# A change to a kernel

A Trainium2 kernel in raw Bass. Each change is traced through the code before it is run; then its result is given, and at the end why.

## The inputs

From the reference program:

~~~python
kernel_name = 'mk_adaln_attn_ffn_d2_seqx_r8_88fc5b'
~~~

The reference program's inputs, by name, type and shape:

~~~text
x: float32 [32, 32, 128]
itok_B_0_8: int32 [32]
itok_B_2_61: int32 [32]
itok_B_0_2: int32 [32]
L0_cond_W1: float32 [10, 128, 32]
L0_cond_b1: float32 [10, 32]
L0_cond_W2: float32 [10, 32, 128]
L0_cond_b2: float32 [10, 128]
L0_cond_gamma: float32 [10, 128]
L0_cond_beta: float32 [10, 128]
L0_attn_Wq: float32 [128, 128]
L0_attn_bq: float32 [128]
L0_attn_Wk: float32 [128, 128]
L0_attn_bk: float32 [128]
L0_attn_Wv: float32 [128, 128]
L0_attn_bv: float32 [128]
L0_attn_Wo: float32 [128, 128]
L0_attn_bo: float32 [128]
L0_cond2_weight: float32 [64, 128, 128]
L0_cond2_bias: float32 [64, 128]
L0_ffn_W1: float32 [128, 512]
L0_ffn_b1: float32 [512]
L0_ffn_A1: float32 [3, 128, 8]
L0_ffn_B1: float32 [3, 8, 512]
L0_ffn_R1: float32 [128, 3]
L0_ffn_W2: float32 [512, 128]
L0_ffn_b2: float32 [128]
L0_ffn_A2: float32 [3, 512, 8]
L0_ffn_B2: float32 [3, 8, 128]
L0_ffn_R2: float32 [512, 3]
L1_cond_expert_wi: float32 [4, 128, 512]
L1_cond_expert_wo: float32 [4, 512, 128]
L1_cond_share_wi: float32 [3, 128, 512]
L1_cond_share_wo: float32 [3, 512, 128]
L1_cond_gate_vecs: float32 [3, 4]
L1_cond_gate_w1: float32 [512, 128]
L1_cond_gate_w2: float32 [128, 4]
L1_attn_Wq: float32 [8, 128, 128]
L1_attn_bq: float32 [8, 128]
L1_attn_Wk: float32 [8, 128, 128]
L1_attn_bk: float32 [8, 128]
L1_attn_Wv: float32 [8, 128, 128]
L1_attn_bv: float32 [8, 128]
L1_attn_Wo: float32 [8, 128, 128]
L1_attn_bo: float32 [8, 128]
L1_attn_ln1_s: float32 [8, 128]
L1_attn_ln1_b: float32 [8, 128]
L1_attn_W1: float32 [8, 128, 512]
L1_attn_b1: float32 [8, 512]
L1_attn_W2: float32 [8, 512, 128]
L1_attn_b2: float32 [8, 128]
L1_attn_ln2_s: float32 [8, 128]
L1_attn_ln2_b: float32 [8, 128]
L1_cond2_wi: float32 [5, 128, 512]
L1_cond2_wo: float32 [5, 512, 128]
L1_cond2_swi: float32 [2, 128, 512]
L1_cond2_swo: float32 [2, 512, 128]
L1_cond2_g1: float32 [384, 128]
L1_cond2_g2: float32 [128, 3]
L1_ffn_q_node_w: float32 [15, 128]
L1_ffn_q_node_b: float32 [15]
L1_ffn_q_w1: float32 [16, 128, 64]
L1_ffn_q_b1: float32 [16, 64]
L1_ffn_q_w2: float32 [16, 64, 128]
L1_ffn_q_b2: float32 [16, 128]
L1_ffn_k_node_w: float32 [15, 128]
L1_ffn_k_node_b: float32 [15]
L1_ffn_k_w1: float32 [16, 128, 64]
L1_ffn_k_b1: float32 [16, 64]
L1_ffn_k_w2: float32 [16, 64, 128]
L1_ffn_k_b2: float32 [16, 128]
L1_ffn_v_node_w: float32 [15, 128]
L1_ffn_v_node_b: float32 [15]
L1_ffn_v_w1: float32 [16, 128, 64]
L1_ffn_v_b1: float32 [16, 64]
L1_ffn_v_w2: float32 [16, 64, 128]
L1_ffn_v_b2: float32 [16, 128]
~~~

## The kernel

This version passes the check below. Parts that the changes do not touch are left out, as marked.

~~~python
from contextlib import ExitStack
import numpy as np
import concourse.bass as bass
from concourse import mybir
F32 = mybir.dt.float32
BF16 = mybir.dt.bfloat16
F32R = mybir.dt.float32r
I32 = mybir.dt.int32
ALU = mybir.AluOpType
ACT = mybir.ActivationFunctionType
AX_X = mybir.AxisListType.X
P = 128
B, S, D = 32, 32, 128
HALVES = (0, 1)
HB = B // 2
HT = HB * S
TILES = HT // P
# ... lines 18 to 20 left out
HEADS, HD = 16, 8
QUAD = 32
HPQ = QUAD // HD
HG = HEADS // HPQ
# ... lines 25 to 27 left out
FF = 512
FC = FF // P
ME, MR = 3, 8
MER = ME * MR
L1E, L1S = 4, 3
TYPES = 3
L2S = 2
LAYERS = 8
TREES, LEAVES, LEAFW = 3, 16, 64
# ... lines 37 to 43 left out
R_LEAF = LV * LAYERS
R_ADAPT = 0
# ... lines 46 to 51 left out
K_IDENT, K_ROPEQ, K_ROPEK, K_VMASK = 32, 32 + P, 32 + 2 * P, 32 + 3 * P
# ... lines 53 to 83 left out
    def step(self, ins):
        ins.then_inc(self.sem, 1)
        self.n += 1
    def sync(self):
        self.eng.wait_ge(self.sem, self.n if self.base is None else self.base + self.n)
    def link(self, ins):
        self.step(ins)
        self.sync()
# ... lines 92 to 98 left out
def network(nc, I, konst, out):
    ctx = ExitStack()
    with ctx:
        def sb(name, shape, dt=F32):
            return ctx.enter_context(nc.sbuf_tensor(name, shape, dt))
        kc = sb("kc", [P, K_END])
        ident, rope_q, rope_k = (kc[:, k:k + P] for k in (K_IDENT, K_ROPEQ, K_ROPEK))
# ... lines 106 to 119 left out
        type_mask = sb("type_mask", [P, TYPES, B])
# ... lines 121 to 126 left out
        rope_bias = sb("rope_bias", [P, 2])
        key_bias = sb("key_bias", [P, HG])
        token_bias = sb("token_bias", [1, D])
# ... lines 130 to 137 stand in the diff
        gate1 = sb("gate1", [P, L1S + 1, D])
        gate2 = sb("gate2", [P, L1S + 1])
        gate1b = sb("gate1b", [P, L2S + 1, D])
        gate2b = sb("gate2b", [P, L2S + 1])
        gvec = sb("gvec", [TYPES, 3, L1E])
        gred = sb("gred", [TYPES, 4])
        type_coef = sb("type_coef", [P, L1E, B])
# ... lines 145 to 155 left out
        cf = sb("cf", [P, 2, HT])
# ... lines 157 to 160 left out
        rv = sb("rv", [P, 2, TILES])
        rstd = sb("rstd", [P, 2, TILES])
# ... lines 163 to 178 stand in the diff
        selt = sb("selt", [TREES * QUAD, 2, HT])
        selb = sb("selb", [TREES * QUAD, 2, HT], BF16)
        with ExitStack() as once:
# ... lines 182 to 187 left out
            arena = sb_once("arena", [P, NE1, 2, FF])
            Z = [sb_once(f"z{h}", [P, 16, HT]) for h in HALVES]
# ... lines 190 to 194 left out
        arena_r = sb("arena_r", [P, NE1, 2, FF], F32R)
        Z_R = []
# ... lines 197 to 202 stand in the diff
        row_parts = Z[1][0:1, 8:14, :].bitcast(BF16).rearrange("p a n -> p (a n)")
        gwide = Z[0][0:TYPES, 11, :].rearrange("p (e n) -> p e n", e=L1E)
        ps = [ctx.enter_context(nc.psum_tensor(f"ps{h}", [P, BANKS, HT], F32)) for h in HALVES]
# ... lines 206 to 209 left out
        S_ = Sems()
        names = """ld_rb p_rb p_own ld_const ld_ids ld_x ld_rows0 ld_rows ld_a1 ld_a ld_b ld_cat ld_c ld_d ld_gv ld_e ld_f0 ld_f1 ld_g ld_h st_out
            dve k_mem p_mm p_mmc p_keyb p_hot
# ... lines 213 to 223 stand in the diff
        block = ctx.enter_context(nc.Block())
        def w_tree(t):
            w = tree_v[:, :] if t == 2 else big[:, t * 2 * LFC * P:(t + 1) * 2 * LFC * P]
            return w.rearrange("p (a c n) -> p a c n", a=2, c=LFC)
        def tok(h, i):
            return slice(i * P, (i + 1) * P)
        def z(h, n, k=1):
            return Z[h][:, n, :] if k == 1 else Z[h][:, n:n + k, :]
        def by_batch(ap):
            return ap.rearrange("p (b s) -> p b s", s=S)
        def row_part(n):
            return row_parts[:, n * 2 * LAYERS * D:(n + 1) * 2 * LAYERS * D]
        def spread(ap, n):
            return ap.unsqueeze(len(ap.shape)).to_broadcast([*ap.shape, n])
# ... lines 238 to 241 left out
        def norm_count(l, h, n):
            first = isinstance(l, int) and l == 0
            last = isinstance(l, int) and l == LAYERS - 1
# ... lines 245 to 265 left out
        def _(sp):
            def load(dst, src, sem):
                sp.dma_start(dst, src).then_inc(S_[sem], 16)
            def row(name):
                return I[name].rearrange("(a n) -> a n", a=1)
# ... lines 271 to 304 left out
            sp.wait_ge(S_["p_rb"], 5)
            for part in range(3):
                load(bias3[part:part + 1, :, :].rearrange("p l d -> p (l d)"), row_part(part), "ld_rb")
            sp.wait_ge(S_["ld_ids"], 48)
# ... lines 309 to 313 left out
            load(gvec[:, 0, :], I["L1_cond_gate_vecs"], "ld_gv")
            for e in range(ME):
                load(ar1[:, e * MR:(e + 1) * MR], I["L0_ffn_A1"][e], "ld_d")
# ... lines 317 to 326 stand in the diff
                load(arena[:, at:at + n, 0, :], I[wi][0:n].rearrange("e d f -> d e f"), sem)
# ... lines 328 to 335 stand in the diff
                one = bass.ds(l, 1)
                for n, q in enumerate("qkvo"):
                    load(wl[s][:, n * D:(n + 1) * D].rearrange("p (a n) -> p a n", a=1),
# ... lines 339 to 347 left out
            sp.wait_ge(S_["ld_rb"], 16 * 5)
            sp.wait_ge(S_["p_mmc"], PREP["cols"])
# ... lines 350 to 353 left out
            sp.wait_ge(S_["dve"], 2)
# ... lines 355 to 358 left out
            sp.wait_ge(S_["c_mm"], 2)
            for t, q in enumerate("qkv"):
                load(w_tree(t)[:, 0].rearrange("p c (a n) -> p (c a) n", a=P // LEAFW),
# ... lines 362 to 369 stand in the diff
                    load_layer(it * 2 + (2 + s), s)
            for h in HALVES:
                sp.wait_ge(S_["h_fin"], h + 1)
                sp.dma_start(out.rearrange("b s d -> (b s) d").rearrange("(n p) d -> p n d", p=P)
                             [:, h * TILES:(h + 1) * TILES, :], yt[:, h]).then_inc(S_["st_out"], 16)
            sp.wait_ge(S_["st_out"], 32)
        @block.gpsimd
        def _(pool):
            nc.gpsimd.memset(filler[:, :], 0.0).then_inc(S_["k_mem"], 1)
            nc.gpsimd.memset(rows0[:, :], 0.0).then_inc(S_["k_mem"], 1)
# ... lines 380 to 389 stand in the diff
                                        ).then_inc(S_["rstd"], 1)
            for h in HALVES:
                root(h + 1, h)
            for n in range(2 * NG):
# ... lines 394 to 399 left out
                nc.gpsimd.tensor_copy(z(h, g % 3).rearrange("p (b j s) -> p b j s", b=GB, j=HPQ),
                                      src.unsqueeze(2).to_broadcast([P, GB, HPQ, S])).then_inc(S_["b_rep"], 1)
            own = Chain(pool, S_["p_own"])
            def split(whole, part, sem):
                own.link(nc.gpsimd.tensor_copy(part(0), whole))
                nc.gpsimd.tensor_tensor(part(1), whole, part(0), ALU.subtract).then_inc(S_[sem], 1)
            def split_weights(k, ffns):
                for f in ffns:
                    if f >= 2:
# ... lines 409 to 414 stand in the diff
                for h, m, n in ((1, l, 0), (0, l, 1), (0, l + 1, 0), (1, l, 1)):
                    root(norm_count(m, h, n) + 2, h)
# ... lines 417 to 421 left out
            last = LAYERS - 1
            for h, n in ((1, 0), (0, 1)):
                root(norm_count(last, h, n) + 2, h)
            pool.wait_ge(S_["ld_g"], 16 * (4 + L2S + TYPES))
# ... lines 426 to 431 left out
            for h in HALVES:
                pool.wait_ge(S_["g_out"], h + 1)
                split(cf[:, h], lambda part: (xn_r, xf_r)[part][:, h], "h_xl")
        @block.scalar
        def _(act):
            def copy(dst, src, sem):
                nc.scalar.activation(dst, src, ACT.Copy).then_inc(S_[sem], 1)
# ... lines 439 to 445 left out
            for c in range(LCH):
                m = min(P, LANGS * ADIM - c * P)
                for h in HALVES:
                    act.wait_ge(S_["a_hid"], 2 * c + h + 1)
                    nc.scalar.activation(z(h, c)[0:m, :], ps[h][0:m, c, :], ACT.Relu,
                                         bias=cols0[0:m, R_ADAPT + c:R_ADAPT + c + 1]).then_inc(S_["a_relu"], 1)
# ... lines 452 to 466 left out
            for n in range(2 * NG):
# ... lines 468 to 474 left out
                nc.scalar.activation(z(h, 4 + g), z(h, 4 + g), ACT.Exp).then_inc(S_["b_exp"], 1)
            for h in HALVES:
                act.wait_ge(S_["b_ctx"], h + 1)
                linear(z(h, 0), ps[h][:, 1, :], cols0[:, R_L0V:R_L0V + 1]).then_inc(S_["b_ctxc"], 1)
# ... lines 479 to 499 stand in the diff
            for h in HALVES:
# ... lines 501 to 528 stand in the diff
            def feature_maps(l, h, s):
                nc.scalar.preload_act_table_set("natural_log_exp_and_others")
                for bank, bias, dst, sem in ((2, V_BK, 6, "f_k"), (0, V_BQ, 4, "f_q")):
                    act.wait_ge(S_[sem], l * 2 + (h + 1))
                    nc.scalar.activation(z(h, dst), ps[h][:, bank, :], ACT.Exp, bias=col(bias, s)).then_inc(S_["f_exp"], 1)
# ... lines 534 to 536 left out
            def ratio(l, h):
# ... lines 538 to 541 left out
                nc.scalar.activation(z(h, 10), z(h, 10), ACT.Exp, scale=-1.0).then_inc(S_["f_ratio"], 1)
# ... lines 543 to 545 left out
            def affine(l, h, s):
                act.wait_ge(S_["f_tr"], norm_count(l, h, 0))
                linear(cf[:, h], ps[h][:, 1, :], col(V_B1, s), col(V_S1, s)).then_inc(S_["f_x"], 1)
            def gelu_h(l, h, s, chunks):
                for c in chunks:
                    act.wait_ge(S_["f_w1"], l * (2 * FC) + (h * FC + c + 1))
                    nc.scalar.activation(z(h, c), ps[h][:, FFN_BANK[c], :], ACT.Gelu_apprx_tanh,
                                         bias=col(V_FF + c, s)).then_inc(S_["f_h"], 1)
# ... lines 554 to 579 left out
            last = LAYERS - 1
            segment(last, 1, 1, last, 0, 1)
# ... lines 582 to 588 stand in the diff
            experts("g", L2S + TYPES, L2S)
            act.wait_ge(S_["p_mm"], PREP["node"])
            copy(node_t[:, :], ps[1][:, 1, 0:TREES * LEAVES], "p_mmc")
# ... lines 592 to 598 left out
            for n in range(TREES * LFC):
                t, c = divmod(n, LFC)
                for h in HALVES:
# ... lines 602 to 604 left out
                    nc.scalar.activation(z(h, 4 + n % 3), ps[h][:, n % 2, :], ACT.Relu,
                                         bias=cols[:, R_LEAF + n:R_LEAF + n + 1]).then_inc(S_["h_relu"], 1)
# ... lines 607 to 611 left out
            for h in HALVES:
                act.wait_ge(S_["h_sub"], h + 1)
                nc.scalar.activation(z(h, 3)[:, 0:HT // 4], z(h, 3)[:, 0:HT // 4], ACT.Exp,
                                     scale=float(1.0 / np.sqrt(D))).then_inc(S_["h_exp"], 1)
        @block.vector
        def _(dve):
# ... lines 618 to 713 left out
            def residual(h, src, old, new, sem):
                V.tensor_tensor(new[:, h].rearrange("p i d -> p (i d)"), src, old[:, h].rearrange("p i d -> p (i d)"),
                                ALU.add).then_inc(S_[sem], 1)
            for h in HALVES:
                dve.wait_ge(S_["b_out"], h + 1)
                residual(h, ps[h][:, 2, :], xt[0], xt[1], "b_res")
            for h in HALVES:
# ... lines 721 to 733 stand in the diff
                    own.link(V.scalar_tensor_tensor(logit[:, h], logit[:, h], 1.0 / MR,
# ... lines 735 to 748 stand in the diff
                                            ALU.mult, ALU.mult))
            V.tensor_copy(gwide[:, :, :], spread(gvec[:, 2, :], P)).then_inc(S_["p_gw"], 1)
            mixture(1)
            for h in HALVES:
                dve.wait_ge(S_["d_out"], h + 1)
                residual(h, ps[h][:, 1, :], xt[1], xt[0], "d_res")
            def x_rest(k, copied, bank):
# ... lines 756 to 822 stand in the diff
                ksum, kv = small[:, h, 0:HB], small[:, h, HB:2 * HB]
                dve.wait_ge(S_["f_exp"], l * 4 + (2 * h + 1))
                own.link(V.tensor_scalar(z(h, 6), z(h, 6), 1.0, 1.0, ALU.min, ALU.subtract))
# ... lines 826 to 843 left out
            def values(l, h):
                dve.wait_ge(S_["f_ratio"], l * 2 + (h + 1))
                V.scalar_tensor_tensor(by_batch(z(h, 12)), by_batch(z(h, 10)), 1.0, spread(small2[:, h, 2 * HB:3 * HB], S),
                                       ALU.subtract, ALU.mult).then_inc(S_["f_u"], 1)
# ... lines 848 to 873 left out
            lead = own.n
# ... lines 875 to 882 left out
            last = LAYERS - 1
# ... lines 884 to 886 left out
            norm_scale(last, 1, 1)
            affine(last, 1, 1)
            for h in HALVES:
# ... lines 890 to 897 stand in the diff
                sc = ps[h][:, 0, 0:TILES * 64].rearrange("p (i k) -> p i k", i=TILES)[:, :, 0:TREES * LEAVES]
                d = dec[:, h]
                own.link(V.tensor_scalar(d.rearrange("p (i t) k -> p i (t k)", i=TILES), sc, 0.0, None, ALU.is_ge))
# ... lines 901 to 903 left out
                at, new, first = 0, 2, 1
                while first < NODES:
                    k = first + 1
                    src = r[:, :, at:at + k]
                    if 2 * k == LEAVES:
                        dst = sel[:, h].rearrange("p i t k -> p (i t) k")[:, :, 0:LEAVES]
                    else:
                        dst = r[:, :, new:new + 2 * k]
# ... lines 912 to 918 left out
                    at, new, first = new, new + 2 * k, first + k
            for h in HALVES:
                dve.wait_ge(S_["h_stc"], h + 1)
                V.tensor_copy(selb[:, h], selt[:, h]).then_inc(S_["h_stb"], 1)
            for n in range(TREES * LFC):
                t, c = divmod(n, LFC)
                for h in HALVES:
                    dve.wait_ge(S_["h_lbc"], 2 * t + h + 1)
                    dve.wait_ge(S_["h_relu"], 2 * n + h + 1)
                    V.scalar_tensor_tensor(z(h, 8 + n % 3), z(h, 12 + t), kc[:, K_LEAF + c:K_LEAF + c + 1], z(h, 4 + n % 3),
                                           ALU.is_equal, ALU.mult).then_inc(S_["h_mask"], 1)
# ... lines 930 to 954 left out
        def _(pe):
            T = nc.tensor
            def turn(dst, srcs, sem, n=P, m=P):
                for i, s in enumerate(srcs):
                    ins = T.transpose(dst[:, i * P:(i + 1) * P], s, ident)
                ins.then_inc(S_[sem], 1)
            def keep_warm(n, bank):
                for _ in range(n):
                    T.matmul(bank, filler[:, :].to_broadcast([P, P]), filler[:, :].to_broadcast([P, HT]), start=True, stop=True)
# ... lines 964 to 1038 left out
            def context(n):
# ... lines 1040 to 1042 left out
                for b in range(GB):
                    for q in range(HG):
                        r = slice(q * QUAD, (q + 1) * QUAD)
                        at = (b * HG + q) * S
# ... lines 1047 to 1058 left out
            for h in HALVES:
                pe.wait_ge(S_["b_ctxc"], h + 1)
                for i in range(TILES):
                    dst = ps[h][:, 2, tok(h, i)]
# ... lines 1063 to 1070 left out
            for h in HALVES:
                pe.wait_ge(S_["b_xf"], h + 1)
                for b in range(HB):
# ... lines 1074 to 1156 stand in the diff
                        pe.wait_ge(S_[k + "_w"], f + 1)
                    for h in HALVES:
                        if n == 0:
# ... lines 1160 to 1166 left out
                def output(n):
                    f, c = items[n]
# ... lines 1169 to 1178 stand in the diff
                        if c == FC - 1:
                            ins.then_inc(S_[k + "_acc"], 1)
# ... lines 1181 to 1201 stand in the diff
                turn(ps[h][:, 3, :], [cf[:, h][:, tok(h, i)] for i in range(TILES)], "f_ft")
            def project(l, h, s, n):
# ... lines 1204 to 1224 left out
            def ffn_in(l, h, s, chunks):
                for c in chunks:
                    if c == 3:
                        pe.wait_ge(S_["f_h"], l * (2 * FC) + (h * FC + 1))
# ... lines 1229 to 1283 left out
            last = LAYERS - 1
# ... lines 1285 to 1294 left out
            turns_back(last, 1, 1)
            for h in HALVES:
# ... lines 1297 to 1305 stand in the diff
            keep_warm(8, ps[0][:, 1, :])
            for h in HALVES:
                pe.wait_ge(S_["g_out"], h + 1)
                for i in range(TILES):
                    dst = ps[h][:, 0, i * 64:i * 64 + TREES * LEAVES]
# ... lines 1311 to 1338 left out
            def leaf_output(n):
                t, c = divmod(n, LFC)
                r = slice(t * QUAD, t * QUAD + LEAVES)
                for h in HALVES:
                    bank = ps[h][:, 2 + t % 2, :]
# ... lines 1344 to 1399 left out
~~~

## The check

Each version is built for the chip and then run in the instruction-level simulator with its race detector on. The run must end, and the outputs must be finite and agree with the reference within bounds. A version can fail by a data race, a semaphore race, a deadlock, NaN or inf, wrong values, a read of memory that it has not written, or a refusal by the build. The simulator fills memory that was never written with NaN and refuses most reads of bytes that still belong to an earlier tile. The race detector takes semaphore waits and drains, with what follows from them, as order. Queue order serves between TensorE's matmuls and transposes, except in the row-tile case below; on another engine it does not order a compute instruction's write after an earlier compute instruction's read, whatever the distance. It also counts as data races, when nothing orders them, two engines on one PSUM bank and 32-partition quadrant, reads included; two matmuls from different row tiles of one tiling mode into one bank and quadrant; and two Pool instructions in which different Q7 cores both read or both write the same 16 partitions, the cores being counted from each operand's start partition. A wait on an engine's compute instruction covers its earlier compute instructions. Most reads of SBUF or PSUM bytes last written under another tensor's name are refused, padding included.

## Change 1, to the kernel above

~~~diff
--- before.py
+++ after.py
@@ -130,8 +130,7 @@
         cat_bias = sb("cat_bias", [CATS, D])
         ar1 = sb("ar1", [P, MER + ME])
         ar2 = sb("ar2", [P, FC, MER + ME])
-        b1aug = sb("b1aug", [MER + 1, FF])
-        b2aug = sb("b2aug", [MER + 1, D])
+        lora_r = sb("lora_r", [3 * QUAD, FF + D], F32R)
         w1f = sb("w1f", [P, FF])
         w2f = sb("w2f", [P, FC, D])
         NE1 = L1S + L1E
@@ -163,16 +162,11 @@
         small = sb("small", [P, 2, 64])
         small2 = sb("small2", [P, 2, 64])
         logit = sb("logit", [P, 2, TILES, ME])
-        zg = sb("zg", [P, 2, TILES, QUAD])
-        zgt = sb("zgt", [QUAD, 2, HT])
-        gx = sb("gx", [P, B])
-        gh = sb("gh", [P, FC * B])
-        gy = sb("gy", [P, B])
-        grel = sb("grel", [P, B])
-        gate2w = sb("gate2w", [P, 4, P])
-        gsm = sb("gsm", [P, 3, B])
-        gexp = sb("gexp", [P, 4, B])
-        gcol = sb("gcol", [P, 4, B])
+        zgt = sb("zgt", [3 * QUAD, 2, HT], F32R)
+        gsm = sb("gsm", [HB, 2, 16])
+        gwb = sb("gwb", [HB, 2, 4, P])
+        gcol = sb("gcol", [P, 2, 4, HB])
+        grel = sb("grel", [P, 2, HB])
         dec = sb("dec", [P, 2, TILES * TREES, LEAVES])
         reach = sb("reach", [P, 2, TILES * TREES, 16])
         sel = sb("sel", [P, 2, TILES, TREES, QUAD])
@@ -197,6 +191,8 @@
         for h in HALVES:
             sb(f"z_low{h}", [P, 4, HT])
             Z_R.append(sb(f"zr{h}", [P, 12, HT], F32R))
+        lora = selt[:, :, :].rearrange("p h n -> p (h n)")[:, 0:FF + D]
+        zg = [Z[h][:, 10, 0:TILES * P].rearrange("p (i r k) -> p i r k", i=TILES, r=P // QUAD) for h in HALVES]
         lang_tok = Z[0][0:16, 14:16, :].rearrange("p a (b s) -> p (a b) s", s=S)
         w_nat = Z[1][:, 14, :].rearrange("p (n d) -> p n d", n=4)
         row_bias = Z[1][0:1, 4:8, :].rearrange("p a n -> p (a n)")
@@ -213,11 +209,11 @@
             p_gw
             x_tr x_f a_hid a_relu a_mask a_out a_tr a_cond var rstd xn
             b_qk b_k b_rep b_qe b_vr b_vx b_sc b_sub b_exp b_pt b_ctx b_ctxc b_out b_res b_tr b_xf
-            c_mm c_out d_r1 d_z d_e d_zt d_ztc d_hid d_relu d_r2 d_out d_res d_tr d_xf
-            e_xl e_w e_hid e_hi e_lo e_acc e_accc e_accd e_gx e_p1 e_p1c e_p2 e_p2c e_sum e_g1 e_g1c e_g2 e_gw e_gl e_ge e_out
+            c_mm c_out d_r1 d_z d_e d_zi d_w d_zt d_ztc d_zl d_hid d_relu d_r2 d_out d_res d_tr d_xf
+            e_xl e_w e_hid e_hi e_lo e_acc e_accc e_accd e_sum e_g1 e_g1c e_g2 e_ge e_gw e_gb e_gbc e_out
             f_q f_k f_v f_vb f_exp f_ln f_den f_ratio f_u f_o f_og f_tr f_x f_y f_ft f_w1 f_h f_w2 f_w2g
             g_res g_tr g_xf
-            g_xl g_w g_hid g_hi g_lo g_acc g_accc g_accd g_gx g_p1 g_p1c g_p2 g_p2c g_sum g_g1 g_g1c g_g2 g_gw g_gl g_ge g_out
+            g_xl g_w g_hid g_hi g_lo g_acc g_accc g_accd g_sum g_g1 g_g1c g_g2 g_ge g_gw g_gb g_gbc g_out
             h_w h_xl h_sc h_sel h_st h_stc h_stb h_lb h_lbc h_hid h_relu h_mask h_acc h_accc h_s h_sub h_exp h_pt h_o h_fin"""
         for n in names.split():
             S_[n]
@@ -317,10 +313,12 @@
                 load(ar2[:, :, e * MR:(e + 1) * MR], I["L0_ffn_A2"][e].rearrange("(c p) r -> p c r", p=P), "ld_d")
             load(ar1[:, MER:MER + ME], I["L0_ffn_R1"], "ld_d")
             load(ar2[:, :, MER:MER + ME], I["L0_ffn_R2"].rearrange("(c p) e -> p c e", p=P), "ld_d")
-            load(b1aug[0:MER, :], I["L0_ffn_B1"].rearrange("e r n -> (e r) n"), "ld_d")
-            load(b1aug[MER:MER + 1, :], row("L0_ffn_b1"), "ld_d")
-            load(b2aug[0:MER, :], I["L0_ffn_B2"].rearrange("e r n -> (e r) n"), "ld_d")
-            load(b2aug[MER:MER + 1, :], row("L0_ffn_b2"), "ld_d")
+            sp.wait_ge(S_["k_mem"], 7)
+            for r in range(0, 3 * QUAD, QUAD):
+                load(lora[r:r + MER, 0:FF], I["L0_ffn_B1"].rearrange("e r n -> (e r) n"), "ld_d")
+                load(lora[r + MER:r + MER + 1, 0:FF], row("L0_ffn_b1"), "ld_d")
+                load(lora[r:r + MER, FF:], I["L0_ffn_B2"].rearrange("e r n -> (e r) n"), "ld_d")
+                load(lora[r + MER:r + MER + 1, FF:], row("L0_ffn_b2"), "ld_d")
             load(w1f[:, :], I["L0_ffn_W1"], "ld_d")
             load(w2f[:, :, :], I["L0_ffn_W2"].rearrange("(c p) n -> p c n", p=P), "ld_d")
             def load_ffns(wi, wo, n, at, sem):
@@ -328,8 +326,8 @@
                 for e in range(n):
                     load(arena[:, at + e, 1, :].rearrange("p (c n) -> p c n", c=FC),
                          I[wo][e].rearrange("(c p) n -> p c n", p=P), sem)
-            load_ffns("L1_cond_expert_wi", "L1_cond_expert_wo", L1E, 0, "ld_e")
-            load_ffns("L1_cond_share_wi", "L1_cond_share_wo", L1S, L1E, "ld_e")
+            load_ffns("L1_cond_share_wi", "L1_cond_share_wo", L1S, 0, "ld_e")
+            load_ffns("L1_cond_expert_wi", "L1_cond_expert_wo", L1E, L1S, "ld_e")
             load(gate1[:, :, :], I["L1_cond_gate_w1"].rearrange("(c p) n -> p c n", p=P), "ld_e")
             load(gate2[:, :], I["L1_cond_gate_w2"], "ld_e")
             def load_layer(l, s):
@@ -362,8 +360,8 @@
                      I[f"L1_ffn_{q}_w1"].rearrange("l d n -> d l n"), "ld_h")
                 load(w_tree(t)[:, 1], I[f"L1_ffn_{q}_w2"].rearrange("(c a) n d -> (a n) c d", a=P // LEAFW), "ld_h")
             sp.wait_ge(S_["e_acc"], 2 * NE1)
-            load_ffns("L1_cond2_wi", "L1_cond2_wo", TYPES, 0, "ld_g")
-            load_ffns("L1_cond2_swi", "L1_cond2_swo", L2S, TYPES, "ld_g")
+            load_ffns("L1_cond2_swi", "L1_cond2_swo", L2S, 0, "ld_g")
+            load_ffns("L1_cond2_wi", "L1_cond2_wo", TYPES, L2S, "ld_g")
             with sp.Fori(0, LAYERS // 2 - 1) as it:
                 for s in range(2):
                     sp.wait_ge(S_["f_y"], it * 4 + (2 * s + 2))
@@ -380,10 +378,9 @@
             nc.gpsimd.memset(rows[:, :], 0.0).then_inc(S_["k_mem"], 1)
             nc.gpsimd.memset(ones[:, :], 1.0).then_inc(S_["k_mem"], 1)
             nc.gpsimd.memset(minus_half[:, :], -0.5).then_inc(S_["k_mem"], 1)
-            nc.gpsimd.memset(zg[:, :, :, :], 0.0).then_inc(S_["k_mem"], 1)
             nc.gpsimd.memset(ones3[:, :], 1.0).then_inc(S_["k_mem"], 1)
+            nc.gpsimd.memset(lora[:, :], 0.0).then_inc(S_["k_mem"], 1)
             pool.wait_ge(S_["k_mem"], 7)
-            nc.gpsimd.memset(zg[:, :, :, MER:MER + 1], 1.0).then_inc(S_["k_mem"], 1)
             def root(n, half):
                 pool.wait_ge(S_["var"], n)
                 nc.gpsimd.tensor_tensor(rstd[:, half, :], rv[:, half, :], minus_half[:, :], ALU.pow
@@ -409,6 +406,14 @@
                         pool.wait_ge(S_[k + "_acc"], 2 * (f - 1))
                     split(arena[:, f].rearrange("p a n -> p (a n)"), lambda part: w_part(f, part), k + "_w")
             pool.wait_ge(S_["b_ctx"], 2)
+            for h in HALVES:
+                own.link(nc.gpsimd.memset(zg[h], 0.0))
+                nc.gpsimd.memset(zg[h][:, :, 0:3, MER:MER + 1], 1.0).then_inc(S_["d_zi"], 1)
+            pool.wait_ge(S_["ld_d"], 16 * (2 * ME + 16))
+            own.link(nc.gpsimd.tensor_copy(lora_r[:, :], lora[:, :]))
+            low = slice(2 * QUAD, 3 * QUAD)
+            nc.gpsimd.tensor_tensor(lora_r[low, :], lora[low, :], lora_r[low, :], ALU.subtract).then_inc(S_["d_w"], 1)
+            pool.wait_ge(S_["d_w"], 1)
             pool.wait_ge(S_["ld_e"], 16 * (4 + L1S + L1E))
             split_weights("e", range(NE1))
             def layer(l):
@@ -479,21 +484,21 @@
             for h in HALVES:
                 act.wait_ge(S_["b_tr"], h + 1)
                 copy(xf[:, h], ps[h][:, 3, :], "b_xf")
-            def mixture(r):
-                for h in HALVES:
-                    act.wait_ge(S_["d_z"], 2 * (2 * r + h) + 1)
-                    nc.scalar.activation(logit[:, h], logit[:, h], ACT.Exp).then_inc(S_["d_e"], 1)
-                for h in HALVES:
-                    act.wait_ge(S_["d_zt"], 2 * r + h + 1)
-                    copy(zgt[:, h], ps[h][0:QUAD, 3, :], "d_ztc")
-            mixture(0)
             act.wait_ge(S_["p_gw"], 1)
             nc.scalar.activation(gvec[:, 1, :], gvec[:, 1, :], ACT.Exp, scale=10.0,
                                  accum_out=gred[:, 1:2]).then_inc(S_["p_gw"], 1)
-            for c in range(FC):
-                for h in HALVES:
-                    act.wait_ge(S_["d_hid"], 2 * c + h + 1)
-                    nc.scalar.activation(z(h, c), ps[h][:, c % 3, :], ACT.Relu).then_inc(S_["d_relu"], 1)
+            def mixture(r):
+                for h in HALVES:
+                    act.wait_ge(S_["d_z"], 4 * r + h + 1)
+                    nc.scalar.activation(logit[:, h], logit[:, h], ACT.Exp).then_inc(S_["d_e"], 1)
+                for h in HALVES:
+                    act.wait_ge(S_["d_zt"], 2 * r + h + 1)
+                    copy(zgt[:, h], ps[h][0:3 * QUAD, 3, :], "d_ztc")
+            mixture(0)
+            for h in HALVES:
+                for c in range(FC):
+                    act.wait_ge(S_["d_hid"], h * FC + c + 1)
+                    nc.scalar.activation(z(h, c), ps[h][:, c, :], ACT.Relu).then_inc(S_["d_relu"], 1)
             mixture(1)
             act.wait_ge(S_["p_mm"], PREP["coef"])
             copy(type_coef[:, :, :].rearrange("p e b -> p (e b)"), ps[0][:, 2, 0:L1E * B], "p_mmc")
@@ -501,28 +506,25 @@
                 act.wait_ge(S_["d_tr"], h + 1)
                 copy(x_part(h, 0), ps[h][:, 3, :], "d_xf")
             def experts(k, n_ffns, shares):
-                lead, last = n_ffns - shares, n_ffns - 1
                 for n, (f, c) in enumerate(ffn_items(n_ffns)):
-                    if (f, c) == (last, 2):
-                        act.wait_ge(S_[k + "_g1"], 1)
-                        nc.scalar.activation(grel[:, :], ps[0][:, 3, 0:B], ACT.Relu).then_inc(S_[k + "_g1c"], 1)
                     for h in HALVES:
                         act.wait_ge(S_[k + "_hid"], 2 * n + h + 1)
                         nc.scalar.activation(hidden_part(h, n, 0), ps[h][:, n % 2, :], ACT.Relu).then_inc(S_[k + "_hi"], 1)
-                    if n == 1:
-                        act.wait_ge(S_[k + "_p1"], 1)
-                        nc.scalar.activation(gh[:, :], ps[0][:, 3, 0:FC * B], ACT.Relu).then_inc(S_[k + "_p1c"], 1)
-                    if n == 3:
-                        act.wait_ge(S_[k + "_p2"], 1)
-                        copy(gy[:, :], ps[0][:, 3, FC * B - B:FC * B], k + "_p2c")
-                    if (f, c) == (last, 2):
-                        act.wait_ge(S_[k + "_gl"], 1)
-                        nc.scalar.activation(gexp[:, 0:shares + 1, :], gexp[:, 0:shares + 1, :], ACT.Exp
-                                             ).then_inc(S_[k + "_ge"], 1)
-                    if c == 0 and f > lead:
+                    if c == 0 and 0 < f <= shares:
                         for h in HALVES:
                             act.wait_ge(S_[k + "_acc"], 2 * (f - 1) + h + 1)
-                            copy(z(h, f - 1 - lead), ps[h][:, 2 + (f - 1) % 2, :], k + "_accc")
+                            copy(z(h, f - 1), ps[h][:, 2 + (f - 1) % 2, :], k + "_accc")
+                for h in HALVES:
+                    act.wait_ge(S_[k + "_g1"], h + 1)
+                    nc.scalar.activation(grel[:, h], ps[h][:, 0, 0:HB], ACT.Relu).then_inc(S_[k + "_g1c"], 1)
+                for h in HALVES:
+                    act.wait_ge(S_[k + "_g2"], 2 * h + 2)
+                    nc.scalar.activation(gsm[:, h, 4:5 + shares], ps[h][0:HB, 1, 0:shares + 1], ACT.Exp,
+                                         bias=gsm[:, h, 8:9], accum_out=gsm[:, h, 9:10]).then_inc(S_[k + "_ge"], 1)
+                for h in HALVES:
+                    act.wait_ge(S_[k + "_gb"], h + 1)
+                    copy(gcol[:, h, 0:shares + 1, :].rearrange("p a b -> p (a b)"),
+                         ps[h][:, 2, 0:(shares + 1) * HB], k + "_gbc")
             experts("e", NE1, L1S)
             def col(r, s):
                 return vl[s][:, r:r + 1]
@@ -582,7 +584,6 @@
             affine(last, 1, 1)
             gelu_h(last, 1, 1, range(FC))
             gelu_f(last, 1)
-            nc.scalar.preload_act_table_set("natural_log_exp_and_others")
             for h in HALVES:
                 act.wait_ge(S_["g_tr"], h + 1)
                 copy(x_part(h, 0), ps[h][:, 2, :], "g_xf")
@@ -721,13 +722,17 @@
                 dve.wait_ge(S_["c_mm"], h + 1)
                 V.tensor_tensor(by_batch(cf[:, h]), by_batch(ps[h][:, 0, :]), spread(cbias_b[:, h * HB:(h + 1) * HB], S),
                                 ALU.add).then_inc(S_["c_out"], 1)
+            dve.wait_ge(S_["ld_gv"], 16)
+            own.link(V.tensor_reduce(gred[:, 0:1], gvec[:, 0, :], AX_X, ALU.max))
+            V.tensor_scalar(gvec[:, 1, :], gvec[:, 0, :], gred[:, 0:1], None, ALU.subtract).then_inc(S_["p_gw"], 1)
             def mixture(r):
-                zr = [ps[h][:, (1, 0)[r], :].rearrange("p (i k) -> p i k", i=TILES) for h in HALVES]
+                zr = [ps[h][:, (3, 0)[r], :].rearrange("p (i k) -> p i k", i=TILES) for h in HALVES]
                 for h in HALVES:
                     dve.wait_ge(S_[("d_r1", "d_r2")[r]], h + 1)
                     own.link(V.tensor_reduce(small[:, h, 0:TILES], zr[h][:, :, MER:MER + ME], AX_X, ALU.max))
                     V.tensor_tensor(logit[:, h], zr[h][:, :, MER:MER + ME], spread(small[:, h, 0:TILES], ME), ALU.subtract
                                     ).then_inc(S_["d_z"], 1)
+                for h in HALVES:
                     dve.wait_ge(S_["d_e"], 2 * r + h + 1)
                     own.link(V.tensor_reduce(small[:, h, 4:4 + TILES], logit[:, h], AX_X, ALU.add))
                     own.link(V.reciprocal(small[:, h, 8:8 + TILES], small[:, h, 4:4 + TILES]))
@@ -735,14 +740,17 @@
                                                     spread(small[:, h, 8:8 + TILES], ME), ALU.mult, ALU.mult))
                     if r == 1:
                         dve.wait_ge(S_["d_zt"], h + 1)
-                    V.tensor_tensor(zg[:, h, :, 0:MER].rearrange("p i (e r) -> p i e r", e=ME),
-                                    zr[h][:, :, 0:MER].rearrange("p i (e r) -> p i e r", e=ME),
-                                    spread(logit[:, h], MR), ALU.mult).then_inc(S_["d_z"], 1)
-            dve.wait_ge(S_["k_mem"], 8)
+                    own.link(V.tensor_tensor(zg[h][:, :, 0, 0:MER].rearrange("p i (e r) -> p i e r", e=ME),
+                                             zr[h][:, :, 0:MER].rearrange("p i (e r) -> p i e r", e=ME),
+                                             spread(logit[:, h], MR), ALU.mult))
+                    V.tensor_copy(zg[h][:, :, 1:3, 0:MER], zg[h][:, :, 0:1, 0:MER].to_broadcast([P, TILES, 2, MER])
+                                  ).then_inc(S_["d_z"], 1)
+                rest = slice(QUAD, 2 * QUAD)
+                for h in HALVES:
+                    dve.wait_ge(S_["d_ztc"], 2 * r + h + 1)
+                    V.tensor_tensor(zgt[rest, h], ps[h][rest, 3, :], zgt[rest, h], ALU.subtract).then_inc(S_["d_zl"], 1)
+            dve.wait_ge(S_["d_zi"], 2)
             mixture(0)
-            dve.wait_ge(S_["ld_gv"], 16)
-            own.link(V.tensor_reduce(gred[:, 0:1], gvec[:, 0, :], AX_X, ALU.max))
-            V.tensor_scalar(gvec[:, 1, :], gvec[:, 0, :], gred[:, 0:1], None, ALU.subtract).then_inc(S_["p_gw"], 1)
             dve.wait_ge(S_["p_gw"], 2)
             own.link(V.reciprocal(gred[:, 2:3], gred[:, 1:2]))
             own.link(V.scalar_tensor_tensor(gvec[:, 2, :], gvec[:, 1, :], gred[:, 2:3], kc[0:TYPES, K_BAND:K_BAND + L1E],
@@ -756,67 +764,52 @@
                 for h in HALVES:
                     dve.wait_ge(S_[copied], h + 1)
                     V.tensor_tensor(x_part(h, 1), ps[h][:, bank, :], x_part(h, 0), ALU.subtract).then_inc(S_[k + "_xl"], 1)
-                for h in HALVES:
-                    V.tensor_copy(gx[:, h * HB:(h + 1) * HB], by_batch(ps[h][:, bank, :])[:, :, 0]).then_inc(S_[k + "_gx"], 1)
             x_rest("e", "d_xf", 3)
-            def experts(k, n_ffns, shares, coef, second):
-                lead, last, m = n_ffns - shares, n_ffns - 1, shares + 1
+            def experts(k, n_ffns, shares, coef):
                 def weigh(e):
                     for h in HALVES:
-                        total = z(h, shares)
+                        total, g = z(h, shares), shares + e
                         product = total if e == 0 else yt[:, h].rearrange("p i d -> p (i d)")
-                        dve.wait_ge(S_[k + "_acc"], 2 * e + h + 1)
-                        V.tensor_tensor(by_batch(product), by_batch(ps[h][:, 2 + e % 2, :]),
+                        dve.wait_ge(S_[k + "_acc"], 2 * g + h + 1)
+                        V.tensor_tensor(by_batch(product), by_batch(ps[h][:, 2 + g % 2, :]),
                                         spread(coef[:, e, h * HB:(h + 1) * HB], S), ALU.mult).then_inc(S_[k + "_accd"], 1)
                         if e > 0:
                             dve.wait_ge(S_[k + "_accd"], 2 * e + h + 1)
                             ins = V.tensor_tensor(total, total, product, ALU.add)
-                            if e == lead - 1:
+                            if g == n_ffns - 1:
                                 ins.then_inc(S_[k + "_sum"], 1)
                             else:
                                 own.step(ins)
                     own.sync()
-                def gates():
-                    logits = ps[0][:, 3, B:B + m * B].rearrange("p (j b) -> p j b", j=m)
-                    ge = gexp[:, 0:m, :]
-                    dve.wait_ge(S_[k + "_g2"], 1)
-                    own.link(V.tensor_reduce(gsm[:, 0, :], logits.rearrange("p j b -> p b j"), AX_X, ALU.max))
-                    V.tensor_tensor(ge, logits, gsm[:, 0:1, :].to_broadcast([P, m, B]), ALU.subtract
-                                    ).then_inc(S_[k + "_gl"], 1)
-                    dve.wait_ge(S_[k + "_ge"], 1)
-                    own.link(V.tensor_reduce(gsm[:, 1, :], ge.rearrange("p j b -> p b j"), AX_X, ALU.add))
-                    own.link(V.reciprocal(gsm[:, 2, :], gsm[:, 1, :]))
-                    own.link(V.tensor_tensor(gcol[:, 0:m, :], ge, gsm[:, 2:3, :].to_broadcast([P, m, B]), ALU.mult))
-                def gate(h, j):
-                    return spread(gcol[:, j, h * HB:(h + 1) * HB], S)
-                def gated(h):
-                    for j in range(m - 1):
-                        g = shares if j == 0 else j - 1
-                        own.step(V.tensor_tensor(by_batch(z(h, g)), by_batch(z(h, g)), gate(h, j), ALU.mult))
-                    own.sync()
-                    for j in range(1, m - 1):
-                        own.link(V.tensor_tensor(z(h, shares), z(h, shares), z(h, j - 1), ALU.add))
                 for n, (f, c) in enumerate(ffn_items(n_ffns)):
                     for h in HALVES:
                         dve.wait_ge(S_[k + "_hi"], 2 * n + h + 1)
                         V.scalar_tensor_tensor(hidden_part(h, n, 1), ps[h][:, n % 2, :], 0.0, hidden_part(h, n, 0),
                                                ALU.max, ALU.subtract).then_inc(S_[k + "_lo"], 1)
-                    if n == 0:
-                        V.tensor_copy(gate2w[:, 0:m, :], spread(second[:, 0:m], P)).then_inc(S_[k + "_gw"], 1)
-                    if c == 0 and 0 < f <= lead:
-                        weigh(f - 1)
-                    if (f, c) == (last, 2):
-                        gates()
-                for h in HALVES:
-                    gated(h)
-                for h in HALVES:
-                    dve.wait_ge(S_[k + "_acc"], 2 * last + h + 1)
-                    own.link(V.tensor_tensor(by_batch(z(h, shares - 1)), by_batch(ps[h][:, 2 + last % 2, :]), gate(h, shares),
-                                             ALU.mult))
-                    V.tensor_tensor(cf[:, h], z(h, shares), z(h, shares - 1), ALU.add).then_inc(S_[k + "_out"], 1)
+                    if c == 0 and f > shares:
+                        weigh(f - 1 - shares)
+                weigh(n_ffns - 1 - shares)
+                m = shares + 1
+                for h in HALVES:
+                    dve.wait_ge(S_[k + "_g2"], 2 * h + 1)
+                    V.tensor_reduce(gsm[:, h, 8:9], ps[h][0:HB, 1, 0:m], AX_X, ALU.max, negate=True
+                                    ).then_inc(S_[k + "_g2"], 1)
+                for h in HALVES:
+                    dve.wait_ge(S_[k + "_ge"], h + 1)
+                    own.link(V.reciprocal(gsm[:, h, 10:11], gsm[:, h, 9:10]))
+                    own.link(V.tensor_scalar(gsm[:, h, 0:m], gsm[:, h, 4:4 + m], gsm[:, h, 10:11], None, ALU.mult))
+                    V.tensor_copy(gwb[:, h, 0:m, :], spread(gsm[:, h, 0:m], P)).then_inc(S_[k + "_gw"], 1)
+                for h in HALVES:
+                    dve.wait_ge(S_[k + "_gbc"], h + 1)
+                    for j in range(m):
+                        g = shares if j == 0 else j - 1
+                        own.step(V.tensor_tensor(by_batch(z(h, g)), by_batch(z(h, g)), spread(gcol[:, h, j, :], S), ALU.mult))
+                    own.sync()
+                    for j in range(1, m - 1):
+                        own.link(V.tensor_tensor(z(h, 0), z(h, 0), z(h, j), ALU.add))
+                    V.tensor_tensor(cf[:, h], z(h, 0), z(h, m - 1), ALU.add).then_inc(S_[k + "_out"], 1)
             dve.wait_ge(S_["p_mmc"], PREP["coef"])
-            dve.wait_ge(S_["ld_e"], 16 * (4 + L1S + L1E))
-            experts("e", NE1, L1S, type_coef, gate2)
+            experts("e", NE1, L1S, type_coef)
             def col(r, s):
                 return vl[s][:, r:r + 1]
             def keys(l, h, s):
@@ -890,8 +883,7 @@
                 dve.wait_ge(S_["f_ft"], norm_count(last, h, 1) + 2)
                 residual(h, ps[h][:, 3, :], xt[0], xt[1], "g_res")
             x_rest("g", "g_xf", 2)
-            dve.wait_ge(S_["ld_g"], 16 * (4 + L2S + TYPES))
-            experts("g", L2S + TYPES, L2S, type_mask, gate2b)
+            experts("g", L2S + TYPES, L2S, type_mask)
             own.step(V.memset(sel[:, :, :, :, :], 0.0))
             for h in HALVES:
                 dve.wait_ge(S_["h_sc"], h + 1)
@@ -1074,83 +1066,66 @@
                     ins = T.matmul(batch(ps[h][:, 0, :], b), w_cat[:, h * HB + b, :], batch(xf[:, h], b),
                                    start=True, stop=True)
                 ins.then_inc(S_["c_mm"], 1)
-            pe.wait_ge(S_["ld_d"], 16 * (2 * ME + 8))
+            pe.wait_ge(S_["ld_d"], 16 * (2 * ME + 16))
             for h in HALVES:
                 pe.wait_ge(S_["c_out"], h + 1)
                 for i in range(TILES):
-                    ins = T.matmul(ps[h][:, 1, i * P:i * P + MER + ME], cf[:, h][:, tok(h, i)], ar1[:, :], start=True, stop=True)
+                    ins = T.matmul(ps[h][:, 3, i * P:i * P + MER + ME], cf[:, h][:, tok(h, i)], ar1[:, :], start=True, stop=True)
                 ins.then_inc(S_["d_r1"], 1)
-            def turn_parts(r):
-                keep_warm(4, ps[0][:, 2, :])
-                for h in HALVES:
-                    pe.wait_ge(S_["d_z"], 2 * (2 * r + h) + 2)
-                    turn(ps[h][0:QUAD, 3, :], [zg[:, h, i, :] for i in range(TILES)], "d_zt")
-            turn_parts(0)
-            for c in range(FC):
-                for h in HALVES:
-                    if c == 0:
-                        pe.wait_ge(S_["d_ztc"], h + 1)
-                    if c >= 3:
-                        pe.wait_ge(S_["d_relu"], 2 * (c - 3) + h + 1)
-                    dst = ps[h][:, c % 3, :]
-                    T.matmul(dst, w1f[:, c * P:(c + 1) * P], cf[:, h], start=True, stop=False)
-                    T.matmul(dst, b1aug[:, c * P:(c + 1) * P], zgt[0:MER + 1, h], start=False, stop=True
+            def base_in(c, h):
+                T.matmul(ps[h][:, c, :], w1f[:, c * P:(c + 1) * P], cf[:, h], start=True, stop=False)
+            def turn_parts(r, h):
+                pe.wait_ge(S_["d_z"], 4 * r + 3 + h)
+                for i in range(TILES):
+                    ins = T.transpose(ps[h][0:3 * QUAD, 3, tok(h, i)], zg[h][:, i, 0:3].rearrange("p r k -> p (r k)"), ident)
+                ins.then_inc(S_["d_zt"], 1)
+            for c in range(FC - 1):
+                for h in HALVES:
+                    base_in(c, h)
+            for h in HALVES:
+                turn_parts(0, h)
+            pe.wait_ge(S_["d_w"], 1)
+            for h in HALVES:
+                pe.wait_ge(S_["d_zl"], h + 1)
+                for c in range(FC):
+                    if c == FC - 1:
+                        base_in(c, h)
+                    T.matmul(ps[h][:, c, :], lora_r[:, c * P:(c + 1) * P], zgt[:, h], start=False, stop=True
                              ).then_inc(S_["d_hid"], 1)
             for h in HALVES:
-                pe.wait_ge(S_["d_relu"], 2 * (FC - 1) + h + 1)
+                pe.wait_ge(S_["d_relu"], (h + 1) * FC)
                 for i in range(TILES):
                     for c in range(FC):
                         ins = T.matmul(ps[h][:, 0, i * P:i * P + MER + ME], z(h, c)[:, tok(h, i)], ar2[:, c, :],
                                        start=(c == 0), stop=(c == FC - 1))
                 ins.then_inc(S_["d_r2"], 1)
-            turn_parts(1)
-            for h in HALVES:
-                pe.wait_ge(S_["d_ztc"], 2 + h + 1)
-                for i in range(TILES):
-                    dst = ps[h][:, 1, tok(h, i)]
-                    for c in range(FC):
-                        T.matmul(dst, z(h, c)[:, tok(h, i)], w2f[:, c, :], start=(c == 0), stop=False)
-                    ins = T.matmul(dst, zgt[0:MER + 1, h, tok(h, i)], b2aug[:, :], start=False, stop=True)
-                ins.then_inc(S_["d_out"], 1)
             pe.wait_ge(S_["p_gw"], 3)
             for e in range(L1E):
                 ins = T.matmul(ps[0][:, 2, e * B:(e + 1) * B], gwide[:, e, :], type_hot[0:TYPES, :], start=True, stop=True)
             ins.then_inc(S_["p_mm"], 1)
+            def base_out(h, tiles):
+                for i in tiles:
+                    for c in range(FC):
+                        T.matmul(ps[h][:, 1, tok(h, i)], z(h, c)[:, tok(h, i)], w2f[:, c, :],
+                                 start=(i == 0 and c == 0), stop=False, skip_group_check=True)
+            def lora_out(h):
+                pe.wait_ge(S_["d_zl"], 2 + h + 1)
+                for i in range(TILES):
+                    ins = T.matmul(ps[h][:, 1, tok(h, i)], zgt[:, h, tok(h, i)], lora_r[:, FF:],
+                                   start=False, stop=(i == TILES - 1), skip_group_check=True)
+                ins.then_inc(S_["d_out"], 1)
+            base_out(0, range(TILES))
+            for h in HALVES:
+                turn_parts(1, h)
+            base_out(1, range(TILES // 2))
+            lora_out(0)
+            base_out(1, range(TILES // 2, TILES))
+            lora_out(1)
             for h in HALVES:
                 pe.wait_ge(S_["d_res"], h + 1)
                 turn(ps[h][:, 3, :], [xt[0][:, h, i, :] for i in range(TILES)], "d_tr")
-            def experts(k, n_ffns, shares, g1):
+            def experts(k, n_ffns, shares, g1, g2):
                 items = ffn_items(n_ffns)
-                lead, last = n_ffns - shares, n_ffns - 1
-                def first_hidden():
-                    pe.wait_ge(S_[k + "_gx"], 2)
-                    for c in range(FC):
-                        ins = T.matmul(ps[0][:, 3, c * B:(c + 1) * B], arena[:, last, 0, c * P:(c + 1) * P], gx[:, :],
-                                       start=True, stop=True)
-                    ins.then_inc(S_[k + "_p1"], 1)
-                def first_output():
-                    pe.wait_ge(S_[k + "_p1c"], 1)
-                    for c in range(FC):
-                        ins = T.matmul(ps[0][:, 3, FC * B - B:FC * B], arena[:, last, 1, c * P:(c + 1) * P],
-                                       gh[:, c * B:(c + 1) * B], start=(c == 0), stop=(c == FC - 1))
-                    ins.then_inc(S_[k + "_p2"], 1)
-                def gate_hidden():
-                    pe.wait_ge(S_[k + "_sum"], 2)
-                    pe.wait_ge(S_[k + "_accc"], 2 * (shares - 1))
-                    pe.wait_ge(S_[k + "_p2c"], 1)
-                    for h in HALVES:
-                        at = slice(h * HB, (h + 1) * HB)
-                        for j in range(shares + 1):
-                            g = shares if j == 0 else j - 1
-                            y = gy[:, at] if j == shares else by_batch(z(h, g))[:, :, 0]
-                            ins = T.matmul(ps[0][:, 3, at], g1[:, j, :], y, start=(j == 0), stop=(j == shares))
-                    ins.then_inc(S_[k + "_g1"], 1)
-                def gate_logits():
-                    pe.wait_ge(S_[k + "_g1c"], 1)
-                    pe.wait_ge(S_[k + "_gw"], 1)
-                    for j in range(shares + 1):
-                        ins = T.matmul(ps[0][:, 3, (j + 1) * B:(j + 2) * B], gate2w[:, j, :], grel[:, :], start=True, stop=True)
-                    ins.then_inc(S_[k + "_g2"], 1)
                 def hidden(n):
                     f, c = items[n]
                     if c == 0:
@@ -1169,10 +1144,10 @@
                     for h in HALVES:
                         pe.wait_ge(S_[k + "_lo"], 2 * n + h + 1)
                         if c == 0 and f >= 2:
-                            if f - 2 < lead:
-                                pe.wait_ge(S_[k + "_accd"], 2 * (f - 2) + h + 1)
+                            if f - 2 < shares:
+                                pe.wait_ge(S_[k + "_accc"], 2 * (f - 2) + h + 1)
                             else:
-                                pe.wait_ge(S_[k + "_accc"], 2 * (f - 2 - lead) + h + 1)
+                                pe.wait_ge(S_[k + "_accd"], 2 * (f - 2 - shares) + h + 1)
                         for m, (a, b) in enumerate(CROSS):
                             ins = T.matmul(ps[h][:, 2 + f % 2, :], w_part(f, a)[:, FF + c * P:FF + (c + 1) * P],
                                            hidden_part(h, n, b), start=(c == 0 and m == 0), stop=(c == FC - 1 and m == 2))
@@ -1181,21 +1156,32 @@
                 for n in range(len(items) + 1):
                     if n < len(items):
                         hidden(n)
-                    if n == 1:
-                        first_hidden()
-                    if n == 3:
-                        first_output()
-                    if n == len(items) - 2:
-                        gate_logits()
                     if n >= 1:
-                        if n == 5:
-                            pe.wait_ge(S_[k + "_p2c"], 1)
                         output(n - 1)
-                    if n == len(items) - 3:
-                        gate_hidden()
+                for h in HALVES:
+                    pe.wait_ge(S_[k + "_accc"], 2 * (shares - 1) + h + 1)
+                    pe.wait_ge(S_[k + "_sum"], h + 1)
+                    for j in range(shares + 1):
+                        g = shares if j == 0 else j - 1
+                        ins = T.matmul(ps[h][:, 0, 0:HB], g1[:, j, :], by_batch(z(h, g))[:, :, 0],
+                                       start=(j == 0), stop=(j == shares))
+                    ins.then_inc(S_[k + "_g1"], 1)
+                for h in HALVES:
+                    pe.wait_ge(S_[k + "_g1c"], h + 1)
+                    if h == 1:
+                        pe.wait_ge(S_[k + "_g2"], 2)
+                    T.matmul(ps[h][0:HB, 1, 0:shares + 1], grel[:, h], g2[:, :], start=True, stop=True
+                             ).then_inc(S_[k + "_g2"], 1)
+                keep_warm(6, ps[0][:, 3, :])
+                for h in HALVES:
+                    pe.wait_ge(S_[k + "_gw"], h + 1)
+                    for j in range(shares + 1):
+                        ins = T.matmul(ps[h][:, 2, j * HB:(j + 1) * HB], gwb[:, h, j, :], ident[0:HB, 0:HB],
+                                       start=True, stop=True)
+                    ins.then_inc(S_[k + "_gb"], 1)
             pe.wait_ge(S_["ld_e"], 16 * (4 + L1S + L1E))
             pe.wait_ge(S_["p_mmc"], PREP["coef"])
-            experts("e", NE1, L1S, gate1)
+            experts("e", NE1, L1S, gate1, gate2)
             for h in HALVES:
                 keep_warm(12, ps[0][:, 1, :])
                 pe.wait_ge(S_["e_out"], h + 1)
@@ -1297,9 +1283,9 @@
                 pe.wait_ge(S_["g_res"], h + 1)
                 turn(ps[h][:, 2, :], [xt[1][:, h, i, :] for i in range(TILES)], "g_tr")
             pe.wait_ge(S_["ld_g"], 16 * (4 + L2S + TYPES))
-            experts("g", L2S + TYPES, L2S, gate1b)
+            experts("g", L2S + TYPES, L2S, gate1b, gate2b)
             pe.wait_ge(S_["ld_h"], 16 * 15)
-            pe.wait_ge(S_["g_out"], 1)
+            pe.wait_ge(S_["g_gbc"], 2)
             T.transpose(ps[1][:, 1, 0:TREES * LEAVES], node_rows[:, :], ident[0:TREES * LEAVES, 0:TREES * LEAVES]
                         ).then_inc(S_["p_mm"], 1)
             pe.wait_ge(S_["p_mmc"], PREP["node"])
~~~

### Trace

1. Hunks in order.
 - Buffers: `b1aug`/`b2aug` become `lora_r` [96,640] F32R. `zg` and the gate scratch go; `zgt` becomes [96,2,512] F32R. New `gsm`, `gwb`, `gcol`, `grel`.
 - Views: `lora` on `selt`, `zg` on slot 10 of each Z.
 - Semaphores: adds d_zi, d_w, d_zl, gb, gbc; drops gx, p1, p1c, p2, p2c, gl.
 - sp: `k_mem` 7 wait, four `lora` loads per 32-row block, shares loaded before experts.
 - Pool: `lora` memset, later `zg` memsets and the `lora_r` split.
 - Act, DVE and PE: phase d regrouped, experts reordered, gate rebuilt over banks 0, 1, 2; one table preload removed.

2. Counts. `k_mem`: filler, rows0, rows, ones, minus_half, ones3, lora make 7, matching both waits; the old wait for 8 is deleted. `ld_d`: 6 in the `ME` loop, 2 for R1 and R2, 12 for `lora`, 2 for w1f and w2f, so 22 = 2*3+16. `ld_e` stays 4+7.

3. Is `lora` fully written before Pool copies it? The memset covers [96,640]; `selt` holds 2*512 columns in 96 partitions. sp loads after `k_mem` 7; Pool copies after 22 loads. Bytes and name (`selt`) agree. Pool never waits on anything sp does after those loads, so no cycle.

4. Do Q7 cores clash in the split? `lora_r[low, :]` starts at partition 64, so counted from the operand start core 0 handles 64-79, which core 4 wrote in the copy. `own.link` waits between, and `pool.wait_ge(S_["d_w"], 1)` separates the subtraction from later Pool work. The Trainium skill asks for exactly such a completion wait between Pool instructions. Closed.

5. Numerics of the three blocks: `lora_r` rows 0-31 and 32-63 hold rounded B, 64-95 the remainder. `zgt` rows 0-31 and 64-95 hold rounded z, 32-63 become `ps - zgt`. The product is hi·hi + lo·hi + hi·lo. Rows 25-31 of each block are zero in both; row 24 is 1 times the bias.

6. `zg` in slot 10. Pool writes it after `b_ctx` 2. Could an earlier user be live? `row_parts` covers `Z[1][0:1, 8:14, :]`, read by the sp loads into `bias3`; its deciding consumer order and the phase-b slot map lie in omitted lines. Nothing printed shows a user after `b_ctx`; `gwide` sits in slot 11, ctx in slot 0, relu in 0-3. DVE waits `d_zi` 2, after both memsets per half. Next writers of those bytes come after `d_tr`, which PE issues after both `turn_parts`.

7. `d_z` per r: first loop gives 4r+1, 4r+2, second 4r+3, 4r+4. Act waits 4r+h+1, PE 4r+3+h. For r=1, h=1: 6 and 8. `d_e`, `d_zt`, `d_ztc`, `d_zl` each count 2r+h+1. In r=1 DVE rewrites `zg` after `d_zt` h+1, so r=0 transposes have read it.

8. Bank 3 in r=0: `d_r1` writes it after `b_xf`, which precedes `c_mm`. DVE reads `zr`, then increments d_z; PE transposes. Act copies; DVE waits `d_ztc` before subtracting from quadrant 1; `base_in(3,h)` comes after `d_zl`. Every pair on that bank is ordered. Banks 0, 1, 2 for early `base_in` were released by c_out, b_ctxc and b_res.

9. Do open groups lose partial sums? `base_in` for c=0..2 opens separate banks, and the transposes clear only bank 3. d_hid runs h*4+c+1, matching Act; d_r2 waits (h+1)*4, so the bank 0 relu has finished.

10. `base_out` puts four tiles in bank 1, starting only at i=0,c=0. The Trainium skill says `first_mm` clears bits over the whole bank and written quadrants; M=128 writes all four, so tiles 1-3 overwrite first and then add. `lora_out` adds with start=False. For h=1 the split into tiles 0-1 and 2-3 issues start once. The residual waits `d_out`, after the last tile.

11. The coefficient matmul now precedes `base_out`: p_gw goes 1 (DVE), 2 (Act), 3 (DVE after mixture 0). Bank 2 of ps[0] was released by d_relu 4; Act copies it after mixture 1, and PE waits p_mmc before the experts. No loop: mixture 1 needs nothing after that copy.

12. Experts, k="e", 7 FFNs, 3 shares. Act copies shares 0,1,2 at f=1,2,3. DVE weighs g=3,4,5 at f=4,5,6 and g=6 after the loop. PE output at f=2 waits accc 1,2; at f=4 accc 5,6; at f=5 accd 1,2; at f=6 accd 3,4. Each is reached earlier by its engine. For k="g" (5, 2): shares copied at f=1,2; g=2,3,4 weighed; f=4 waits accd 1,2. Arena order matches: shares first in both loads, and `coef` indexes experts from 0.

13. Gate: g1 goes into bank 0 after accc and sum; hidden n=26's readers were covered by `_lo`. `_g2` has two incrementing engines: PE 1, DVE 2, PE 3 after its wait for 2, DVE 4. The waits 1, 2, 3, 4 force that sequence, so no increment order can vary.

14. `gsm` layout with shares=3: exp in 4-7, negated max in 8, sum in 9, reciprocal in 10, weights in 0-3. No overlap; each written before read. Act's exp reads bank 1 after DVE's reduction has incremented. `gwb` [16,128] against the 16×16 identity gives [128,16] gates in bank 2, whose last accumulation was read before `_sum`. `keep_warm` hits bank 3 of ps[0], whose reader (weigh of f=5, or f=3 for g) also precedes `_sum`.

15. Does in-place scaling race with PE's read of z? `_gbc` follows gb, gw, ge, g2, g1c, g1, so no. z0 collects z1..z(m-2), then z(m-1): four terms for m=4, three for m=3. The linked adds order the chain.

16. Phase end: the transpose into ps[1] bank 1 waits `g_gbc` 2, after Act's exp there. The removed preload leaves Exp to an automatic load; the Trainium skill says the compiler back end places one.

17. Space: gwb, gcol, gsm and grel add 4864 B; the removals give back about 5000 B, and `lora_r` equals b1aug plus b2aug. Usage does not grow.

18. Forecast: no printed line yields a fault. The riskiest new access is Pool's memset of slot 10, held by `pool.wait_ge(S_["b_ctx"], 2)` before it and `d_zi` after; the remaining doubt is an omitted slot-10 user. A pass is expected.

Verdict before the run: it passes the check (chance of passing: 77 in 100).

### Result

The version passed the check.

## Why change 1 passed

A near version failed with a data race:

~~~text
RaceCondition: Serialization hazard (Pool instruction with Q7 core 0 reading SBUF partitions 64-79 then Pool instruction with Q7 core 4 reading SBUF partitions 64-79): the earlier instruction is Pool instruction #28 and engine Pool is only synchronized with Pool instructions through #27 when the current instruction issues; two Q7 cores both reading, or both writing, the same 16 SBUF partitions at the same time can corrupt data and hang the Pool engine (seen on trn2 hardware). Make the Pool engine wait for the earlier instruction's completion before it issues the current one.
Earlier instruction:
[cut]
~~~

From that version to this one:

~~~diff
--- before.py
+++ after.py
@@ -414,4 +414,5 @@
             low = slice(2 * QUAD, 3 * QUAD)
             nc.gpsimd.tensor_tensor(lora_r[low, :], lora[low, :], lora_r[low, :], ALU.subtract).then_inc(S_["d_w"], 1)
+            pool.wait_ge(S_["d_w"], 1)
             pool.wait_ge(S_["ld_e"], 16 * (4 + L1S + L1E))
             split_weights("e", range(NE1))
~~~

The riskiest place is Pool's tail of the `lora_r` split. `lora_r[low, :]` and `lora[low, :]` start at partition 64, so in the subtraction core 0 works on partitions 64-79. The next Pool compute instruction is the first copy in `split_weights`: its `arena[:, f]` starts at partition 0, so there core 4 reads 64-79.

The added `pool.wait_ge(S_["d_w"], 1)` makes Pool wait for the subtraction's completion. The only difference from the near version is this line. Without it, the message reports Q7 core 0 and then core 4, both reading 64-79, with Pool synchronised only through #27 when the earlier instruction is #28. The pair is likely the subtraction and that first copy, since the message's listing is cut. The wait on `ld_e` concerns loads and orders no Pool instruction.

The deciding rule, that two cores may not both read or both write the same 16 partitions unordered, comes from the check and the message. The Trainium skill states the neighbouring case, reading what another core wrote, which `own.link` covers between the copy and the subtraction. Whether the passing version is clean on a chip is not run.

The trace in hindsight. The forecast was right. Step 4 decided it: it named the shifted core count and both waits. Its "exactly such a completion wait" is too strong for the `d_w` wait: the skill page gives that rule for reading partitions another core wrote, while the hazard here is two reads.

Step 17's "about 5000 B" is 5376: zg 1024, gx, gy and grel 384, gh 512, gate2w 2048, gsm 384, gexp 512, gcol 512. The addition of 4864 holds.

Step 5's "Row 24 is 1 times the bias" fails for the middle block, where `zgt` becomes 1 - 1 = 0.

Step 3's "Pool never waits on anything sp does after those loads" is false: Pool later waits on `ld_e` and `ld_g`, which sp issues after them. There is still no cycle: sp issues the `ld_e` loads with no wait after the `lora` loads, and the `e_acc` wait before the `ld_g` loads needs only Pool work that precedes Pool's `ld_g` wait.

Step 6 rested on left-out lines for users of slot 10; the pass settles that doubt for the simulator.

To carry over. When a Pool instruction on a slice starting at a nonzero partition is followed by one starting at partition 0, count the Q7 cores from each operand's start and look for a completion wait between them, even if both only read the shared partitions.
